# Reordering of the token-phase tail and the expert-phase start: last-group stores of x3 and y, early plan loads, first weight splits

A Trainium2 kernel in raw Bass, reviewed for correctness before it was run.

## The reference

~~~python
import numpy as np
import jax
import jax.numpy as jnp
def _softmax(x, axis=-1):
    return jax.nn.softmax(x, axis=axis)
def _gelu(x):
    return jax.nn.gelu(x, approximate=True)
def _silu(x):
    return jax.nn.silu(x)
def _sigmoid(x):
    return jax.nn.sigmoid(x)
def _layernorm(x, axis=-1, eps=1e-05):
    m = jnp.mean(x, axis=axis, keepdims=True)
    v = jnp.var(x, axis=axis, keepdims=True)
    return (x - m) / jnp.sqrt(v + eps)
def _scatter_add(tgt, idx, src, axis=0):
    return tgt.at[idx].add(src)
def _segment_sum(src, seg, n):
    return jax.ops.segment_sum(src, seg, n)
kernel_name = 'mk_flamingo_gated_d2_seqx_r2_fb4553'
def setup_inputs(seed: int=0):
    np.random.seed(seed)
    _w = jnp.asarray
    def _rec_inputs():
        import jax
        import jax.numpy as jnp
        _rk = jax.random.key(seed)
        x = -0.0001033 + 0.9999 * jax.random.normal(jax.random.fold_in(_rk, 1), (4, 2048, 512), jnp.float32)
        _lenS = 2048 - jax.random.randint(jax.random.fold_in(_rk, 7), (4,), 0, max(1, 2048 // 4) + 1, jnp.int32)
        _lenS2 = 77 - jax.random.randint(jax.random.fold_in(_rk, 8), (4,), 0, max(1, 77 // 4) + 1, jnp.int32)
        _ctx_1024P = jax.random.normal(jax.random.fold_in(_rk, 11), (4, 16, 512), jnp.float32)
        _ctx_1024c = jax.random.dirichlet(jax.random.fold_in(_rk, 511), 0.3 * jnp.ones((16,), jnp.float32), (4, 77))
        _ctx_1024t = jnp.einsum('bsk,bkd->bsd', _ctx_1024c, _ctx_1024P)
        _ctx_1024t = _ctx_1024t * jax.lax.rsqrt(jnp.mean(jnp.square(_ctx_1024t)) + 1e-12) * 0.953939
        ctx_1024 = -0.000292821 + 1.00034 * (_ctx_1024t + 0.3 * jax.random.normal(jax.random.fold_in(_rk, 611), (4, 77, 512), jnp.float32))
        _validS = jnp.arange(2048)[None, :] < _lenS[:, None]
        _validS2 = jnp.arange(77)[None, :] < _lenS2[:, None]
        _causal = jnp.tril(jnp.ones((2048, 2048), dtype=bool))
        mask_BxS2_bf0 = jnp.logical_not(jnp.ones((4, 77), dtype=bool))
        mask_BxS2_bk1 = jnp.broadcast_to(_validS2[:, :], (4, 77))
        _g = jax.random.normal(jax.random.fold_in(_rk, 9001), (2, 2), jnp.float32)
        _g = jnp.sign(_g) * jnp.maximum(jnp.abs(_g), 1.0) + (_g == 0) * 1.0
        g_xattn = _g[0]
        g_ffn = _g[1]
        return (x, ctx_1024, mask_BxS2_bf0, mask_BxS2_bk1, g_xattn, g_ffn)
    x, ctx_1024, mask_BxS2_bf0, mask_BxS2_bk1, g_xattn, g_ffn = _rec_inputs()
    def _L0_xattn_setup():
        import jax, jax.numpy as jnp
        import numpy as np
        from jax import lax
        B, T, F = (32, 128, 512)
        CONV_UNITS = 1024
        SHORT_UNITS = 1024
        RATE = 4
        key = jax.random.key(seed)
        k1, k2, k3 = jax.random.split(key, 3)
        inputs = jax.random.normal(k1, (B, T, F), dtype=jnp.float32)
        memory = jax.random.normal(k2, (B, CONV_UNITS + SHORT_UNITS, F), dtype=jnp.float32)
        conv_w = jax.random.normal(k3, (RATE, F, F), dtype=jnp.float32) * 0.02
        conv_b = jnp.zeros((F,), dtype=jnp.float32)
        return {'inputs': inputs, 'memory': memory, 'conv_w': conv_w, 'conv_b': conv_b, 'conv_units': CONV_UNITS, 'short_units': SHORT_UNITS, 'rate': RATE}
    _L0_xattn_all = _L0_xattn_setup()
    _L0_xattn_in = {k: v for k, v in _L0_xattn_all.items() if k in ('conv_w', 'conv_b')}
    del _L0_xattn_all
    def _L0_ffn_setup():
        import jax, jax.numpy as jnp
        import numpy as np
        BLOCK_SIZE = 32
        FP6_E2M3_MAX = 7.5
        def _build_fp6_e2m3_grid():
            vals = set()
            for bits in range(64):
                s = bits >> 5 & 1
                e = bits >> 3 & 3
                m = bits & 7
                v = m / 8.0 if e == 0 else (1.0 + m / 8.0) * 2.0 ** (e - 1)
                vals.add(-v if s else v)
            return np.array(sorted(vals), dtype=np.float32)
        _GRID = jnp.asarray(_build_fp6_e2m3_grid())
        def _nearest_on_grid(x, grid):
            idx = jnp.clip(jnp.searchsorted(grid, x), 0, grid.shape[0] - 1)
            idx_lo = jnp.maximum(idx - 1, 0)
            v_hi = grid[idx]
            v_lo = grid[idx_lo]
            return jnp.where(jnp.abs(x - v_lo) <= jnp.abs(x - v_hi), v_lo, v_hi)
        def _mx_quantize(t, eps=1e-30):
            rows, K = t.shape
            blocks = t.reshape(rows, K // BLOCK_SIZE, BLOCK_SIZE)
            scales = jnp.maximum(jnp.max(jnp.abs(blocks), axis=-1) / FP6_E2M3_MAX, eps)
            q = _nearest_on_grid(blocks / scales[..., None], _GRID)
            return (q, scales)
        key = jax.random.key(seed)
        k1, k2, k3 = jax.random.split(key, 3)
        x = jax.random.normal(k1, (8, 4096, 512), dtype=jnp.float32)
        weight = jax.random.normal(k2, (512, 512), dtype=jnp.float32) * 0.02
        bias = jax.random.normal(k3, (512,), dtype=jnp.float32) * 0.02
        return {'x': x, 'weight': weight, 'bias': bias}
    _L0_ffn_all = _L0_ffn_setup()
    _L0_ffn_in = {k: v for k, v in _L0_ffn_all.items() if k in ('weight', 'bias')}
    del _L0_ffn_all
    def _L1_xattn_setup():
        import jax, jax.numpy as jnp
        import numpy as np
        key = jax.random.key(seed)
        ks = jax.random.split(key, 6)
        B, P, Q, D_IN, D_H = (8, 1024, 1024, 512, 512)
        passage = jax.random.normal(ks[0], (B, P, D_IN), dtype=jnp.float32)
        question = jax.random.normal(ks[1], (B, Q, D_IN), dtype=jnp.float32)
        rep = jax.random.normal(ks[2], (B, Q, D_H), dtype=jnp.float32)
        p_mask = jnp.zeros((B, P), dtype=bool)
        q_mask = jax.random.randint(ks[3], (B, Q), 0, 2).astype(bool)
        limit = np.sqrt(6.0 / (D_IN + D_H))
        U_w = jax.random.uniform(ks[4], (D_H, D_IN), dtype=jnp.float32, minval=-limit, maxval=limit)
        D_param = jnp.ones((1, D_H), dtype=jnp.float32)
        return {'passage': passage, 'p_mask': p_mask, 'question': question, 'q_mask': q_mask, 'rep': rep, 'U_w': U_w, 'D_param': D_param}
    _L1_xattn_all = _L1_xattn_setup()
    _L1_xattn_in = {k: v for k, v in _L1_xattn_all.items() if k in ('U_w', 'D_param')}
    del _L1_xattn_all
    def _L1_ffn_setup():
        import jax, jax.numpy as jnp
        import numpy as np
        N_EXPERTS = 8
        CAP_FACTOR = 1.25
        BATCH, SEQ, DMODEL, DFF = (4, 1024, 512, 2048)
        key = jax.random.key(seed)
        k0, k1, k2, k3 = jax.random.split(key, 4)
        x = jax.random.normal(k0, (BATCH, SEQ, DMODEL), dtype=jnp.float32)
        Wr = jax.random.normal(k1, (DMODEL, N_EXPERTS), dtype=jnp.float32) * 0.02
        W1 = jax.random.normal(k2, (N_EXPERTS, DMODEL, DFF), dtype=jnp.float32) * 0.02
        W2 = jax.random.normal(k3, (N_EXPERTS, DFF, DMODEL), dtype=jnp.float32) * 0.02
        return {'x': x, 'Wr': Wr, 'W1': W1, 'W2': W2}
    _L1_ffn_all = _L1_ffn_setup()
    _L1_ffn_in = {k: v for k, v in _L1_ffn_all.items() if k in ('Wr', 'W1', 'W2')}
    del _L1_ffn_all
    return {'x': x, 'ctx_1024': ctx_1024, 'mask_BxS2_bf0': mask_BxS2_bf0, 'mask_BxS2_bk1': mask_BxS2_bk1, 'g_xattn': g_xattn, 'g_ffn': g_ffn, 'L0_xattn_conv_w': _L0_xattn_in['conv_w'], 'L0_xattn_conv_b': _L0_xattn_in['conv_b'], 'L0_ffn_weight': _L0_ffn_in['weight'], 'L0_ffn_bias': _L0_ffn_in['bias'], 'L1_xattn_U_w': _L1_xattn_in['U_w'], 'L1_xattn_D_param': _L1_xattn_in['D_param'], 'L1_ffn_Wr': _L1_ffn_in['Wr'], 'L1_ffn_W1': _L1_ffn_in['W1'], 'L1_ffn_W2': _L1_ffn_in['W2']}
def reference(x, ctx_1024, mask_BxS2_bf0, mask_BxS2_bk1, g_xattn, g_ffn, L0_xattn_conv_w, L0_xattn_conv_b, L0_ffn_weight, L0_ffn_bias, L1_xattn_U_w, L1_xattn_D_param, L1_ffn_Wr, L1_ffn_W1, L1_ffn_W2):
    import jax
    import jax.numpy as jnp
    def _L0_xattn_ref(inputs, memory, conv_w, conv_b, conv_units, short_units, rate):
        import jax, jax.numpy as jnp
        import numpy as np
        from jax import lax
        B, T, F = (32, 128, 512)
        CONV_UNITS = 1024
        SHORT_UNITS = 1024
        RATE = 4
        b, t, f = inputs.shape
        conv_mem = memory[:, :conv_units]
        short_mem = memory[:, -short_units:]
        old_memory = short_mem[:, :t]
        compression = lax.conv_general_dilated(old_memory, conv_w, window_strides=(rate,), padding='VALID', dimension_numbers=('NWC', 'WIO', 'NWC')) + conv_b
        tc = compression.shape[1]
        new_short = jnp.concatenate([short_mem[:, t:], inputs], axis=1)
        new_conv = jnp.concatenate([conv_mem[:, tc:], compression], axis=1)
        return jnp.concatenate([new_conv, new_short], axis=1)
    def _L0_ffn_ref(x, weight, bias):
        import jax, jax.numpy as jnp
        import numpy as np
        BLOCK_SIZE = 32
        FP6_E2M3_MAX = 7.5
        def _build_fp6_e2m3_grid():
            vals = set()
            for bits in range(64):
                s = bits >> 5 & 1
                e = bits >> 3 & 3
                m = bits & 7
                v = m / 8.0 if e == 0 else (1.0 + m / 8.0) * 2.0 ** (e - 1)
                vals.add(-v if s else v)
            return np.array(sorted(vals), dtype=np.float32)
        _GRID = jnp.asarray(_build_fp6_e2m3_grid())
        def _nearest_on_grid(x, grid):
            idx = jnp.clip(jnp.searchsorted(grid, x), 0, grid.shape[0] - 1)
            idx_lo = jnp.maximum(idx - 1, 0)
            v_hi = grid[idx]
            v_lo = grid[idx_lo]
            return jnp.where(jnp.abs(x - v_lo) <= jnp.abs(x - v_hi), v_lo, v_hi)
        def _mx_quantize(t, eps=1e-30):
            rows, K = t.shape
            blocks = t.reshape(rows, K // BLOCK_SIZE, BLOCK_SIZE)
            scales = jnp.maximum(jnp.max(jnp.abs(blocks), axis=-1) / FP6_E2M3_MAX, eps)
            q = _nearest_on_grid(blocks / scales[..., None], _GRID)
            return (q, scales)
        batch_shape = x.shape[:-1]
        in_features = x.shape[-1]
        x2 = x.astype(jnp.float32).reshape(-1, in_features)
        w2 = weight.astype(jnp.float32)
        xq, xs = _mx_quantize(x2)
        wq, ws = _mx_quantize(w2)
        xd = (xq * xs[..., None]).reshape(x2.shape)
        wd = (wq * ws[..., None]).reshape(w2.shape)
        out = xd @ wd.T + bias
        return out.reshape(*batch_shape, -1)
    def _L1_xattn_ref(passage, p_mask, question, q_mask, rep, U_w, D_param):
        import jax, jax.numpy as jnp
        import numpy as np
        Up = jax.nn.relu(jnp.einsum('bpi,hi->bph', passage, U_w))
        Uq = jax.nn.relu(jnp.einsum('bqi,hi->bqh', question, U_w))
        Uq = D_param[0] * Uq
        scores = jnp.einsum('bph,bqh->bpq', Up, Uq)
        scores = jnp.where(q_mask[:, None, :], -jnp.inf, scores)
        alpha = jax.nn.softmax(scores, axis=2)
        return jnp.einsum('bpq,bqh->bph', alpha, rep)
    def _L1_ffn_ref(x, Wr, W1, W2):
        import jax, jax.numpy as jnp
        import numpy as np
        N_EXPERTS = 8
        CAP_FACTOR = 1.25
        BATCH, SEQ, DMODEL, DFF = (4, 1024, 512, 2048)
        B, S, D = x.shape
        E = W1.shape[0]
        cap = int(CAP_FACTOR * B * S / E)
        t = x.reshape(-1, D)
        probs = jax.nn.softmax(t @ Wr, axis=-1)
        idx = jnp.argmax(probs, axis=-1)
        pmax = jnp.max(probs, axis=-1)
        onehot = jax.nn.one_hot(idx, E, dtype=jnp.int32)
        pos = jnp.sum(jnp.cumsum(onehot, axis=0) * onehot, axis=-1) - 1
        kept = pos < cap
        flat = idx * cap + jnp.minimum(pos, cap - 1)
        disp = jnp.zeros((E * cap, D), t.dtype).at[flat].add(t * kept[:, None].astype(t.dtype))
        ein = disp.reshape(E, cap, D)
        h = jax.nn.relu(jnp.einsum('ecd,edf->ecf', ein, W1))
        eout = jnp.einsum('ecf,efd->ecd', h, W2).reshape(E * cap, D)
        comb = jnp.where(kept[:, None], eout[flat], t)
        factor = jnp.where(kept, pmax, jnp.ones_like(pmax))
        out = (comb * factor[:, None]).reshape(B, S, D)
        return out
    x = x + jnp.tanh(g_xattn[0]) * _L0_xattn_ref(ctx_1024, _layernorm(x, axis=-1), L0_xattn_conv_w, L0_xattn_conv_b, 1024, 1024, 4)
    x = x + jnp.tanh(g_ffn[0]) * _L0_ffn_ref(_layernorm(x, axis=-1), L0_ffn_weight, L0_ffn_bias)
    x = x + jnp.tanh(g_xattn[1]) * _L1_xattn_ref(_layernorm(x, axis=-1), mask_BxS2_bf0, ctx_1024, mask_BxS2_bk1, ctx_1024, L1_xattn_U_w, L1_xattn_D_param)
    x = x + jnp.tanh(g_ffn[1]) * _L1_ffn_ref(_layernorm(x, axis=-1), L1_ffn_Wr, L1_ffn_W1, L1_ffn_W2)
    return x
_drawn_inputs = setup_inputs
def setup_inputs(seed=0):
    import zlib
    import numpy as np
    out = dict(_drawn_inputs(seed))
    spreads = {'g_ffn': (-1.0, 0.6), 'L0_xattn_conv_b': (0.0, 0.556), 'L1_xattn_D_param': (1.0, 0.2)}
    factors = {}
    for name, (base, spread) in spreads.items():
        noise = np.random.default_rng([zlib.crc32(name.encode()), seed]).standard_normal(out[name].shape)
        drawn = base * np.exp(spread * noise) if base else spread * noise
        out[name] = jnp.asarray(drawn.astype(out[name].dtype))
    for name, factor in factors.items():
        out[name] = (out[name] * factor).astype(out[name].dtype)
    return out
~~~

## The kernel before

This version passed the check below.

Parts that the change does not touch are left out, as marked.

~~~python
import math
from contextlib import ExitStack
import concourse.bass as bass
from concourse import mybir
F32 = mybir.dt.float32
F32R = mybir.dt.float32r
BF16 = mybir.dt.bfloat16
FP8 = mybir.dt.float8e4
I32 = mybir.dt.int32
U8 = mybir.dt.uint8
ALU = mybir.AluOpType
ACT = mybir.ActivationFunctionType
AX = mybir.AxisListType
P = 128
EPS = 1e-5
def ds(start, size):
    return bass.ds(start, size)
def flamingo_two_layers(nc, x, ctx, kmask, g_xattn, g_ffn, conv_w, conv_b, ffn_w, ffn_b, u_w, d_param,
                        wr, w1, w2, out):
    B, S, D = x.shape
    L = ctx.shape[1]
    E, _, F = w1.shape
    RATE = conv_w.shape[0]
    KB = D // P
    T = 4
    G = T * P
    NG = B * S // G
    NQ = S // G
    N = B * S
    HALF = S // 2
    TC = (L - RATE) // RATE + 1
    CW = TC * RATE
    KEEP_A = HALF - TC
    BLK = 32
    NB = D // BLK
    CAP = int(1.25 * N / E)
    CT = CAP // P
    NC = E * CT
    CH = 2
    CN = CH * P
    FB = F // P
    KT = CAP // P
    MAXU = 2 * E
    MAXC = E * ((KT - 1) // CH)
    CI = MAXC + 8
    BEHIND = 2
    FQ = 4
    NF = FB // FQ
    RING = 8
    assert NQ == 4 and KB == 4 and B * TC <= P and D == 512 and CAP % CN == 0 and KT == 10 and MAXU <= MAXC
    comp_d = nc.dram_tensor("comp_d", [B * TC, D], F32, kind="Internal").ap()
    uq_d = nc.dram_tensor("uq_d", [B, P, 2 * KB * L], F32, kind="Internal").ap()
    cx_d = nc.dram_tensor("cx_d", [B, L, 2 * D], F32, kind="Internal").ap()
    t_d = nc.dram_tensor("t_d", [N + 1, D], F32, kind="Internal").ap()
    x3_d = nc.dram_tensor("x3_d", [N + 1, D], F32, kind="Internal").ap()
    slot_d = nc.dram_tensor("slot_d", [P * NC, 2], F32, kind="Internal").ap()
# ... lines 57 to 59 left out
    with top:
        def mem(stack):
            return lambda name, shape, dt: stack.enter_context(nc.sbuf_tensor(name, shape, dt))
        def sem(name):
            return top.enter_context(nc.semaphore(name))
# ... lines 65 to 70 left out
        bank = [top.enter_context(nc.psum_tensor(f"bank{i}", [P, 512], F32)) for i in range(8)]
# ... lines 72 to 80 left out
        def tb(name, shape, dt):
            size = math.prod(shape[1:]) * {F32: 4, F32R: 4, I32: 4, BF16: 2, FP8: 1}[dt]
            smalls_size[0] += -(-size // 32) * 32
            return tok.enter_context(nc.sbuf_tensor(name, shape, dt))
# ... lines 85 to 120 left out
        with nc.sbuf_tensor("stage", [P, RING, 2, D], F32) as stage:
# ... lines 122 to 124 left out
        with nc.sbuf_tensor("cw_a", [P, RATE // 2, KB, D], F32) as cw_a:
# ... lines 126 to 132 left out
        X = tb("X", [P, T * T, D], F32)
        LATE = NG - 2
# ... lines 135 to 146 left out
        LN = 2 * T + 1
# ... lines 148 to 164 left out
        STAGES = 6
        STEPS = NG + STAGES - 1
        def final(g):
            return isinstance(g, int) and g == NG - 1
        def groups(t):
# ... lines 170 to 180 left out
        with setup:
# ... lines 182 to 226 left out
            CXP = 6
            CXN = -(-KB * B // CXP)
            DVE_STEPS = ["zero", *[f"xst{b}" for b in range(B)], *[f"xmv{b}" for b in range(B)],
# ... lines 230 to 235 left out
            PE_STEPS = [*[f"xcT{k}" for k in range(KB)], "comp", *[f"wd{k}" for k in range(KB)],
# ... lines 237 to 239 left out
            ACT_STEPS = ["xln", "xrs", "onesr", *[f"us{k}" for k in range(KB)], "unm", "umean", *[f"wd{k}" for k in range(KB)],
# ... lines 241 to 243 left out
            bank_of = {f"{name}{n}": at for name, banks in
                       (("xcT", (1, 2, 1, 2)), ("wd", (1, 2, 6, 0)), ("uw", (3, 4, 5, 7)), ("cxT", (6, 0, 3)), ("uq", (4, 5, 6, 0)))
                       for n, at in enumerate(banks)}
            bank_of.update({"comp": 7, "keysum": 7, "wrsum": 7, "anyk": 7, "cwr": 5})
            POOL_STEPS = 14
# ... lines 249 to 260 left out
        junk_d = tb("junk_d", [P, T, D], F32)
        x3 = tb("x3", [P, 2 * T, D], F32)
        tt = tb("tt", [P, T, D], F32)
        y = tb("y", [P, T, D], F32)
        with nc.sbuf_tensor("plan_room", [P, 1536], F32) as plan_room:
# ... lines 266 to 287 left out
        def scratch(n):
            at = taken[0]
            taken[0] = at + n
            assert taken[0] <= 1536 - P
            return plan[:, at:at + n]
        tot = scratch(E)
        steps = scratch(KT - 1)
# ... lines 295 to 305 left out
        PLANNED, UNITS_PLANNED = 29, 21
        c_one, c_tot, c_v, c_io = (sem("c_" + n) for n in ("one", "tot", "v", "io"))
        tok.close()
        exp = ExitStack()
        with exp:
            eb = mem(exp)
            inT = eb("inT", [P, KB, 2, CN], F32R)
            inT_hi, inT_lo = inT[:, :, 0, :], inT[:, :, 1, :]
            slots = eb("slots", [P, NC, 2], F32)
            eb("stage_room", [P, RING, 2, D], F32)
            w1_hi = eb("w1_hi", [P, KB, F], F32R)
# ... lines 317 to 322 left out
            with nc.sbuf_tensor("part", [P, 2, CN], F32) as part:
# ... lines 324 to 326 left out
            with nc.sbuf_tensor("hT_lo", [P, 4, CN], F32R) as hT_lo:
# ... lines 328 to 360 left out
            def w2_block(f):
                return stage[:, f % RING, 1, :]
            def load(eng, ap, top_value, least=0):
                return nc.values_load(ap, engines=[eng.engine], min_val=least, max_val=top_value)
            def expert_units(eng, e):
                begin = load(eng, unit_first[:, ds(e, 1)], MAXU)
                end = load(eng, unit_first[:, ds(e + 1, 1)], MAXU, 1)
                return begin, end
            def expert_chunks(eng, e):
                begin = load(eng, chunk_first[:, ds(e, 1)], MAXC)
                last = load(eng, chunk_last[:, ds(e, 1)], MAXC)
                return begin, last
            def experts_on_sync(sp):
                def load_weights(e, done=0, end=FB):
# ... lines 375 to 385 left out
            def experts_on_gpsimd(pool, last_y):
# ... lines 387 to 390 left out
                def put(src, idx, s):
                    pool.indirect_dma_start(out=of, out_offset=bass.IndirectOffsetOnAxis(ap=idx, axis=0),
                                            in_=src, in_offset=None, bounds_check=N - 1,
                                            oob_is_err=False).then_inc(s, 16)
                def split_w1(e):
                    for f in range(FB):
                        pool.wait_ge(e_h1, e * FB + f + 1)
                        settled(pool)
                        fs = slice(f * P, f * P + P)
                        pool.tensor_tensor(w1_lo[:, :, fs], w1_block(f), w1_hi[:, :, fs].bitcast(F32),
                                           ALU.subtract).then_inc(e_split[f % RING], 1)
                def chunk_inputs(c):
                    at = load(pool, chunk_col[:, ds(c, 1)], NC - CH)
                    pool.tensor_copy(idx_t[:, :], slots[:, ds(at, CH), 0].bitcast(I32)).then_inc(e_it, 1)
                    pool.wait_ge(e_it, c + 1)
                    settled(pool)
                    for i in range(CH):
                        fetch(tg[:, i, :], t_d, idx_t[:, i:i + 1], e_gt)
                def unit_inputs(u):
                    at = load(pool, unit_col[:, ds(u, 1)], NC - 1)
                    pool.tensor_copy(idx_tu[:, :], slots[:, ds(at, 1), 0].bitcast(I32)).then_inc(u_it, 1)
                    pool.wait_ge(u_it, u + 1)
                    settled(pool)
                    fetch(tgu[:, :], t_d, idx_tu[:, 0:1], u_gt)
                def unit(u):
                    pool.wait_ge(u_T, u + 1)
                    settled(pool)
                    unit_inputs(u + 1)
                    pool.wait_ge(u_out, u + 1)
                    settled(pool)
                    put(obu[:, :], idx_xu[:, 0:1], u_sc)
                    pool.wait_ge(u_sc, (u + 1) * 16)
                    settled(pool)
                    at = load(pool, unit_col[:, ds(u, 1)], NC - 1)
                    pool.tensor_copy(idx_xu[:, :], slots[:, ds(at, 1), 0].bitcast(I32)).then_inc(u_ix, 1)
                    pool.tensor_copy(gpu[:, :], slots[:, ds(at, 1), 1]).then_inc(u_ix, 1)
                    pool.wait_ge(u_ix, (u + 1) * 2)
                    settled(pool)
                    fetch(xgu[:, :], x3_d, idx_xu[:, 0:1], u_gx)
                def chunk(c):
                    pool.wait_ge(e_T, c + 1)
# ... lines 432 to 435 left out
                    for i in range(CH):
                        put(ob[:, i, :], idx_x[:, i:i + 1], e_sc)
                    pool.wait_ge(e_sc, (c + 1) * (16 * CH))
                    settled(pool)
                    at = load(pool, chunk_col[:, ds(c, 1)], NC - CH)
                    pool.tensor_copy(idx_x[:, :], slots[:, ds(at, CH), 0].bitcast(I32)).then_inc(e_ix, 1)
                    pool.tensor_copy(gp[:, :], slots[:, ds(at, CH), 1]).then_inc(e_ix, 1)
                    pool.wait_ge(e_ix, (c + 1) * 2)
                    settled(pool)
                    for i in range(CH):
                        fetch(xg[:, i, :], x3_d, idx_x[:, i:i + 1], e_gx)
                pool.memset(idx_x[:, :], N).then_inc(e_ini, 1)
                pool.memset(idx_xu[:, :], N).then_inc(e_ini, 1)
                pool.memset(obu[:, :], 0.0).then_inc(e_ini, 1)
                pool.wait_ge(c_v, UNITS_PLANNED)
                pool.wait_ge(e_slots, 16)
                pool.wait_ge(s_t, 16 * NG)
                unit_inputs(0)
                last_y()
                pool.wait_ge(c_v, PLANNED)
                chunk_inputs(0)
                pool.wait_ge(s_x3, 16 * NG)
                pool.wait_ge(s_y, 16 * NG)
                pool.memset(ob[:, :, :], 0.0).then_inc(e_ini, 1)
                pool.wait_ge(e_ini, 4)
                with pool.Fori(0, E - 1) as e:
                    begin, end = expert_units(pool, e)
                    with pool.Fori(begin, end) as u:
                        unit(u)
                    first_c, last_c = expert_chunks(pool, e)
                    with pool.Fori(first_c, last_c) as c:
                        chunk(c)
                    chunk(last_c)
                    split_w1(e + 1)
                begin, end = expert_units(pool, E - 1)
                with pool.Fori(begin, end) as u:
                    unit(u)
                first_c, all_c = expert_chunks(pool, E - 1)
# ... lines 474 to 488 left out
            def experts_on_scalar(act):
                def chunk_inputs(c):
# ... lines 491 to 493 left out
                    for i in range(CH):
                        act.activation(inT_hi[:, :, i * P:i * P + P], tbk[i][:, :].rearrange("p (k c) -> p k c", k=KB),
                                       ACT.Copy).then_inc(e_ih, 1)
                def unit_inputs(u):
                    act.wait_ge(u_T, u + 1)
                    act.activation(uT_hi[:, :, :], unit_tb[:, :].rearrange("p (k c) -> p k c", k=KB),
                                   ACT.Copy).then_inc(u_ih, 1)
                def first_high(which, f):
# ... lines 502 to 506 left out
                    else:
                        act.wait_ge(v_x3, T * (NG - T + f // T + 1))
                        act.activation(w2_hi[:, f, :], w2_block(f), ACT.Copy).then_inc(e_h2, 1)
                def split_high(e, f, last):
# ... lines 511 to 520 left out
                def unit(u, opening=False):
# ... lines 522 to 536 left out
                    turned(2)
                    unit_inputs(u + 1)
                    turned(3)
                    if opening:
# ... lines 541 to 545 left out
                        if following is not None and f > BEHIND:
                            split_high(following, f - BEHIND - 1, c)
                        act.wait_ge(e_sum, c * FB + f + 1)
                        if f >= 4:
                            act.wait_ge(e_m2, c * FB + f - 3)
                        act.activation(hT_hi[:, f % 4, :], hb[f % 4][:, 0:CN], ACT.Relu).then_inc(e_hh, 1)
                    chunk_inputs(c + 1)
                    if following is not None:
                        for f in range(FB - BEHIND - 1, FB):
                            split_high(following, f, c)
                def experts():
                    act.sem_inc(u_h, NF)
                    for f in range(RING + 2, RING + 4):
                        first_high(1, f)
                        first_high(2, f)
                    unit_inputs(0)
                    for f in range(RING + 4, FB):
                        first_high(1, f)
                        first_high(2, f)
                    act.wait_ge(c_v, PLANNED)
                    act.wait_ge(s_y, 16 * NG)
                    act.wait_ge(s_t, 16 * NG)
                    begin, end = expert_units(act, 0)
                    with act.Fori(begin, end) as u:
                        unit(u, True)
                    act.sem_inc(e_ih, CH)
                    first_c, last_c = expert_chunks(act, 0)
                    with act.Fori(first_c, last_c) as c:
                        chunk(c)
                    chunk(last_c, 1)
                    with act.Fori(1, E - 1) as e:
                        begin, end = expert_units(act, e)
                        with act.Fori(begin, end) as u:
                            unit(u)
                        first_c, last_c = expert_chunks(act, e)
                        with act.Fori(first_c, last_c) as c:
                            chunk(c)
                        chunk(last_c, e + 1)
                    begin, end = expert_units(act, E - 1)
                    with act.Fori(begin, end) as u:
                        unit(u)
                    first_c, all_c = expert_chunks(act, E - 1)
# ... lines 588 to 590 left out
            def experts_on_tensor(pe):
# ... lines 592 to 676 left out
                            weights(e, f)
                            if f == 0:
                                pe.wait_ge(e_il, (c + 1) * CH)
                            first_product(f)
                        if f == FB:
                            pe.wait_ge(u_out, end + 1)
                            pe.wait_ge(u_il, end + 1)
                            turn_chunk(c + 1)
                        if f >= BEHIND:
                            pe.wait_ge(e_hl, c * FB + FB + f - BEHIND + 1)
                            if f == BEHIND:
                                pe.wait_ge(e_out, c + 1)
                            second_product(f - BEHIND)
                pe.sem_inc(u_tr, NF)
                pe.sem_inc(u_m2, NF)
                turn_unit(0)
                pe.wait_ge(c_v, PLANNED)
                begin, end = expert_units(pe, 0)
                first_c, last_c = expert_chunks(pe, 0)
                with pe.Fori(begin, end) as u:
                    unit(0, u, None)
                pe.wait_ge(o_il, end * CH)
                settled(pe)
                pe.sem_inc(e_T, 1)
                with pe.Fori(first_c, last_c) as c:
                    chunk(0, c, end)
                chunk(0, last_c, end)
                with pe.Fori(1, E - 1) as e:
                    begin, end = expert_units(pe, e)
                    first_c, last_c = expert_chunks(pe, e)
                    with pe.Fori(begin, end) as u:
                        unit(e, u, first_c)
                    with pe.Fori(first_c, last_c) as c:
                        chunk(e, c, end)
                    chunk(e, last_c, end)
                begin, end = expert_units(pe, E - 1)
                first_c, all_c = expert_chunks(pe, E - 1)
                with pe.Fori(begin, end) as u:
                    unit(E - 1, u, first_c)
                with pe.Fori(first_c, all_c) as c:
                    chunk(E - 1, c, end)
            def experts_on_vector(dve):
                def chunk_inputs(c):
                    for i in range(CH):
                        dve.wait_ge(e_ih, c * CH + i + 1)
                        dve.tensor_tensor(inT_lo[:, :, i * P:i * P + P], tbk[i][:, :].rearrange("p (k c) -> p k c", k=KB),
                                          inT_hi[:, :, i * P:i * P + P].bitcast(F32), ALU.subtract).then_inc(e_il, 1)
                def unit_inputs(u):
                    dve.wait_ge(u_ih, u + 1)
                    dve.tensor_tensor(uT_lo[:, :, :], unit_tb[:, :].rearrange("p (k c) -> p k c", k=KB),
# ... lines 727 to 731 left out
                LAG = BEHIND + 2
# ... lines 733 to 737 left out
                def unit(u, opening=False):
# ... lines 739 to 745 left out
                    turned(2)
                    unit_inputs(u + 1)
                    turned(3)
                    if opening:
# ... lines 750 to 755 left out
                def chunk(c, following=None):
# ... lines 757 to 774 left out
                    if following is not None:
                        for f in range(FB - LAG, FB):
                            split_w2(following, f)
                def first_low(which, f):
                    fs = slice(f * P, f * P + P)
                    if which == 1:
                        dve.wait_ge(e_h1, f + 1)
                        dve.wait_ge(p_cs, NG)
                        dve.tensor_tensor(w1_lo[:, :, fs], w1_block(f), w1_hi[:, :, fs].bitcast(F32),
                                          ALU.subtract).then_inc(e_split[f % RING], 1)
                    else:
                        for s, value in ((a_sq, T * NG), (a_sd, T * LATE), (s_x3, 16 * (NG - 1)), (s_x3, 16 * NG))[f // T:][:1]:
                            dve.wait_ge(s, value)
                        if f // T >= 2:
                            dve.wait_ge(a_tt, T * (NG + f // T - 3))
                            dve.wait_ge(g_y, T * (NG + f // T - 3))
                        split_w2(0, f)
                def experts():
                    dve.sem_inc(u_hl, NF)
                    dve.sem_inc(u_out, 1)
                    dve.sem_inc(e_out, 1)
                    for f in range(RING // 2, RING):
                        first_low(1, f)
                        first_low(2, f)
                    unit_inputs(0)
                    for f in range(RING, FB):
                        first_low(1, f)
                        first_low(2, f)
                    begin, end = expert_units(dve, 0)
                    with dve.Fori(begin, end) as u:
                        unit(u, True)
                    dve.sem_inc(e_hl, FB)
                    dve.sem_inc(e_il, CH)
                    first_c, last_c = expert_chunks(dve, 0)
                    with dve.Fori(first_c, last_c) as c:
                        chunk(c)
                    chunk(last_c, 1)
                    with dve.Fori(1, E - 1) as e:
                        begin, end = expert_units(dve, e)
                        with dve.Fori(begin, end) as u:
                            unit(u)
                        first_c, last_c = expert_chunks(dve, e)
                        with dve.Fori(first_c, last_c) as c:
                            chunk(c)
                        chunk(last_c, e + 1)
                    begin, end = expert_units(dve, E - 1)
                    with dve.Fori(begin, end) as u:
                        unit(u)
                    first_c, all_c = expert_chunks(dve, E - 1)
                    with dve.Fori(first_c, all_c) as c:
                        chunk(c)
                return first_low, experts
        token_block = ExitStack()
        block = token_block.enter_context(nc.Block())
        @block.sync
        def _(sp):
            def rows(r0, n):
                return xf[ds(r0, n), :]
            def load_group(b, q):
# ... lines 834 to 843 left out
                m0, m1 = m // 16 * 16 - 16 * (m % 16 == 0), m + (P - m) // 16 * 16 - 16 * ((P - m) % 16 == 0)
                last_rows = lambda at, n: rows(r + shift + G - P + at, n)
                rest = {1: lambda at, n: comp_d[ds(b * TC + at - m, n), :],
                        3: lambda at, n: ctx.rearrange("b l d -> (b l) d")[ds(b * L + at - m, n), :]}.get(q, last_rows)
                for at, end, source in ((0, m0, last_rows), (m0, m, last_rows), (m, m1, rest), (m1, P, rest)):
                    sp.dma_start(xs[at:end, T - 1, :], source(at, end - at)).then_inc(s_xs, 16)
                wait(sp, s_x, 16 * g)
                settled(sp)
                if not isinstance(g, int) or g >= T:
                    wait(sp, v_x3, T * (g - 3))
                    settled(sp)
                sp.dma_start(X[:, q * T:q * T + T, :], rows(r, G).rearrange("(j p) d -> p j d", p=P)).then_inc(s_x, 16)
# ... lines 856 to 897 left out
            sp.dma_start(t_d[N:N + 1, :], zrow).then_inc(w_init, 16)
            sp.dma_start(x3_d[N:N + 1, :], zrow).then_inc(w_init, 16)
            sp.wait_ge(k_pool, POOL_STEPS)
            sp.dma_start(slot_d.rearrange("(p c) w -> p (c w)", p=P),
# ... lines 902 to 934 left out
        def _(pool):
            def scatter_slots(g):
                wait(pool, v_flat, g + 1)
                settled(pool)
                for j in range(T):
                    pool.indirect_dma_start(
                        out=slot_d, out_offset=bass.IndirectOffsetOnAxis(ap=flat[:, j:j + 1], axis=0),
                        in_=pay[:, j, :], in_offset=None, bounds_check=P * NC - 1, oob_is_err=False).then_inc(s_slot, 16)
            def y_of(g):
                wait(pool, v_ys, 3 * (g + 1))
                wait(pool, s_y, 16 * g)
                settled(pool)
                for j in range(T):
                    pool.tensor_scalar(y[:, j:j + 1, :], x3[:, ds((g % 2) * T + j, 1), :], y_sc[:, j:j + 1], y_nb[:, j:j + 1],
                                       ALU.mult, ALU.add).then_inc(g_y, 1)
            def body(z, a, b, c, d, e, beside=None):
                if a is not None:
# ... lines 952 to 1037 left out
        def _(act):
# ... lines 1039 to 1071 left out
            def body(z, a, b, c, d, e, beside=(None, None)):
# ... lines 1073 to 1101 left out
                if e is not None:
                    er = e * G
                    xe = (e % 2) * T
                if d is not None:
                    wait(act, v_sm, 3 * d + 2)
                    settled(act)
                    for j in range(T):
                        act.activation(al[:, j, :], p_sc[:, j, :], ACT.Exp, bias=nbx[:, j:j + 1],
                                       scale=rs_c[:, ds((d % T) * T + j, 1)], accum_out=ssm[:, j:j + 1]).then_inc(a_al, 1)
                if final(d):
                    chances()
                if d is not None:
# ... lines 1114 to 1117 left out
                if a is not None:
                    rstd("b", a)
                    wait(act, v_ln["b"], LN * (a + 1))
                    wait(act, p_bt, T * a)
                    normed("b", n1, lambda j: X[:, ds((a % T) * T + j, 1), :], a_n1)
                if not final(d):
                    chances()
                if e is not None:
                    wait(act, v_ys, 3 * e + 1)
                    wait(act, s_t, 16 * e)
                    settled(act)
                    for j in range(T):
                        act.activation(tt[:, j, :], x3[:, ds(xe + j, 1), :], ACT.Identity, bias=nb_d[:, j:j + 1],
                                       scale=rs_d[:, j:j + 1]).then_inc(a_tt, 1)
                    wait(act, a_tt, T * (e + 1))
                    act.dma_start(t_d[ds(er, G), :].rearrange("(j p) e -> p j e", p=P), tt[:, :, :]).then_inc(s_t, 16)
                    if d is not None:
                        wait(act, v_x3, T * d + 1)
                    act.dma_start(x3_d[ds(er, G), :].rearrange("(j p) e -> p j e", p=P),
                                  x3[:, ds(xe, T), :]).then_inc(s_x3, 16)
                up(0)
                if final(e):
                    for f in range(2):
                        high(1, f + RING)
                        high(2, f + RING)
                if e is not None:
                    wait(act, g_y, T * (e + 1))
                    act.dma_start(of[ds(er, G), :].rearrange("(j p) e -> p j e", p=P), y[:, :, :]).then_inc(s_y, 16)
                if b is not None:
                    squares(lambda j: X[:, ds((b % T) * T + j, 1), :], b, sum_c, nm_c, sq_c, a_sq, v_x2, a_mc, junk)
                if final(c):
                    for f in range(RING // 2):
                        high(2, f)
                up(1)
                if final(c):
                    for f in range(RING // 2, RING):
                        high(2, f)
                if b is not None:
                    rstd_of_squares("c", b, sq_c, a_sq, rs_c[:, ds((b % T) * T, T)])
                if c is not None:
                    wait(act, p_lt, c + 1)
# ... lines 1159 to 1173 left out
                if z is not None and opening:
                    rstd("a", z)
                for j in range(T):
                    second_hi(j)
                if c is not None:
                    wait(act, p_cs, c + 1)
                    wait(act, p_cr, c)
                    act.activation(sT[:, :], b_s[0:L, :], ACT.Identity, bias=maskb[:, ds(c, 1)]).then_inc(a_st, 1)
                if final(c):
                    high(1, 0)
                if final(d):
                    for f in range(1, RING):
                        high(1, f)
                if late(d):
                    rstd_late(d)
                elif d is not None:
                    squares(lambda j: x3[:, ds((d % 2) * T + j, 1), :], d, sum_d, nm_d, sq_d, a_sd, v_x3, a_md, junk_d)
                    rstd_of_squares("d", d, sq_d, a_sd, rs_d[:, :])
            act.wait_ge(l_gate, 32)
            act.activation(gates[:, :], g_raw[:, :], ACT.Tanh).then_inc(k_gates, 1)
            act.preload_act_table_set("natural_log_exp_and_others")
            act.wait_ge(k_pool, POOL_STEPS)
            act.wait_ge(k_dve, dve_at[f"xmv{B - 1}"])
            act.activation(xln[:, :], xmv[:, :, 1], ACT.Ln, bias=eps[0:CW, :]).then_inc(k_act, 1)
            act.wait_ge(k_act, act_at["xln"])
            act.activation(xrs[:, :], xln[:, :], ACT.Exp, scale=-0.5).then_inc(k_act, 1)
            body(*groups(0))
            act.wait_ge(ready, 1)
            act.activation(onesr[:, :], onesf[:, :], ACT.Copy).then_inc(k_act, 1)
            act.wait_ge(l_uf, 16)
            for k in range(KB):
# ... lines 1205 to 1249 left out
        def _(pe):
# ... lines 1251 to 1260 left out
            def body(z, a, b, c, d, e, beside=None):
# ... lines 1262 to 1272 left out
                def attend(j):
# ... lines 1274 to 1282 left out
                    if j >= 2:
                        wait(pe, v_x3, T * d + j - 1)
                    elif c is not None:
                        wait(pe, v_cl, T * c + j + 1)
# ... lines 1287 to 1331 left out
                def turn_second(j):
# ... lines 1333 to 1337 left out
                    if d is not None and j < 2:
                        wait(pe, v_x3, T * d + 3 + j)
                    if c is not None and j >= 2:
                        wait(pe, v_ul, KB * c + 1 + j)
# ... lines 1342 to 1487 left out
        def _(dve):
# ... lines 1489 to 1531 left out
            def body(z, a, b, c, d, e, beside=(None, None, None)):
# ... lines 1533 to 1546 left out
                def add_attention(j):
                    if d is None:
                        return
                    if j == 0:
                        wait(dve, v_scf, d + 1)
                        wait(dve, a_md, min(d, LATE) if isinstance(d, int) else d)
                        if not isinstance(d, int) or d >= 2:
                            wait(dve, s_x3, 16 * (d - 1))
                            wait(dve, g_y, T * (d - 1))
                    wait(dve, p_co, T * d + j + 1)
                    xb = tile_of(d, j).rearrange("p o d -> p (o d)")
                    dve.scalar_tensor_tensor(out=x3[:, ds((d % 2) * T + j, 1), :].rearrange("p o d -> p (o d)"),
                                             in0=o_banks[j % 2][:, :], scalar=scf[:, j:j + 1], in1=xb,
                                             op0=ALU.mult, op1=ALU.add, accum_out=sum_d[:, j:j + 1]).then_inc(v_x3, 1)
                def positions():
                    if e is None:
# ... lines 1563 to 1573 left out
                def scale_of_y():
                    if e is None:
                        return
                    if late(e):
                        wait(dve, a_tt, T * e)
                        wait(dve, g_y, T * e)
                        dve.scalar_tensor_tensor(out=nb_d[:, :], in0=ln["b"][1][:, :, 0], scalar=-1.0, in1=rs_d[:, :],
                                                 op0=ALU.mult, op1=ALU.mult).then_inc(v_ys, 1)
# ... lines 1582 to 1587 left out
                def routed():
# ... lines 1589 to 1594 left out
                    slots_of(e)
                def late_stats(j, at=NG - 1):
                    if not isinstance(d, int) or d != at:
                        return
                    wait(dve, v_x3, T * d + j + 1)
                    settled(dve)
                    dve.bn_stats(ln["b"][0][:, j, :], x3[:, (d % 2) * T + j, :]).then_inc(v_sd, 1)
                def late_means():
                    for j in range(T):
# ... lines 1604 to 1626 left out
                def first_scale():
# ... lines 1628 to 1636 left out
                    dve.tensor_tensor(a_m[:, :], rs[:, :], mg[:, ds(rz, T)], ALU.mult).then_inc(s, 1)
                    wait(dve, s, at + 1)
                    dve.tensor_tensor(a_sc[:, :], a_m[:, :], ng[:, ds(rz, T)], ALU.add).then_inc(s, 1)
                    dve.scalar_tensor_tensor(out=nb[:, :], in0=mv[:, :, 0], scalar=-1.0, in1=a_m[:, :],
# ... lines 1641 to 1762 left out
                if d is not None:
# ... lines 1764 to 1781 left out
                    dve.tensor_tensor(counts[:, :], counts[:, :], ohs[:, :], ALU.add).then_inc(v_oh, 1)
                if final(c):
                    for j in range(T):
                        late_stats(j, LATE)
# ... lines 1786 to 1887 left out
            def chain(instruction):
                instruction.then_inc(c_v, 1)
                n[0] += 1
                dve.wait_ge(c_v, n[0])
            dve.wait_ge(c_tot, 1)
            by = lambda v, n: v.rearrange("o (a b) -> o a b", b=n)
# ... lines 1894 to 1918 left out
            for i in (1, 0):
                span = (E - 1) * CI
                hit_i = by(hit[:, i * span:i * span + span], CI)
                at_i = first[:, i * (E + 1) + 1:i * (E + 1) + E]
                moved_i = moved[:, i * CI:i * CI + CI]
                chain(dve.tensor_tensor(hit_i, cidx.unsqueeze(1).to_broadcast([1, E - 1, CI]),
                                        at_i.unsqueeze(2).to_broadcast([1, E - 1, CI]), ALU.is_ge))
                chain(dve.tensor_tensor(hit_i, hit_i, coef[:, i * (E - 1):(i + 1) * (E - 1)].unsqueeze(2)
                                        .to_broadcast([1, E - 1, CI]), ALU.mult))
                chain(dve.tensor_reduce(moved_i, hit[:, i * span:i * span + span].rearrange("o (e c) -> o c e", c=CI),
                                        AX.X, ALU.add))
                if i == 1:
                    chain(dve.scalar_tensor_tensor(out=moved_i, in0=cidx, scalar=shift0[:, 0:1], in1=moved_i,
                                                   op0=ALU.add, op1=ALU.add))
                    chain(dve.tensor_scalar(unit_col, moved_i, float(NC - 1), None, ALU.min))
                    chain(dve.tensor_copy(unit_first, first[:, E + 1:2 * E + 2]))
                    assert n[0] == UNITS_PLANNED
                    for f in range(RING // 2):
                        low(1, f)
                        if f >= 2:
                            low(2, f)
                else:
                    chain(dve.scalar_tensor_tensor(out=moved_i, in0=cidx, scalar=float(CH), in1=moved_i,
                                                   op0=ALU.mult, op1=ALU.add))
                    chain(dve.tensor_scalar(chunk_col, moved_i, float(NC - CH), None, ALU.min))
            chain(dve.tensor_copy(chunk_first, first[:, 0:E + 1]))
            chain(dve.tensor_scalar(chunk_last[:, 0:E - 1], first[:, 1:E], -1.0, None, ALU.add))
            chain(dve.tensor_copy(chunk_last[:, E - 1:E], first[:, E:E + 1]))
            assert n[0] == PLANNED
            experts()
        token_block.close()
_INS = ["x", "ctx_1024", "mask_BxS2_bk1", "g_xattn", "g_ffn", "L0_xattn_conv_w", "L0_xattn_conv_b",
        "L0_ffn_weight", "L0_ffn_bias", "L1_xattn_U_w", "L1_xattn_D_param", "L1_ffn_Wr", "L1_ffn_W1", "L1_ffn_W2"]
def kernel(**inputs):
# ... lines 1953 to 1958 left out
    for name in _INS:
        a = _np.ascontiguousarray(inputs[name])
        arrays[f"in_{name}_dram"] = a
        args.append(nc.dram_tensor(f"in_{name}_dram", a.shape, _mybir.dt.from_np(a.dtype), kind="ExternalInput").ap())
    shape = tuple(inputs["x"].shape)
    args.append(nc.dram_tensor("out_0_dram", shape, _mybir.dt.float32, kind="ExternalOutput").ap())
# ... lines 1965 to 1968 left out
~~~

## The change

The change shortens the passage from the last token group to the first expert unit. ScalarE stores the late x3 groups as soon as their statistics are finished, and it defers the last y store until after the first unit's inputs, so it no longer stalls on GpSimd in the last step. GpSimd, ScalarE and TensorE read their unit plan values as soon as `UNITS_PLANNED` is reached. VectorE splits weight blocks 4 to 7 in the gap after the unit plan instead of at the head of `experts()`.

~~~diff
--- before.py
+++ after.py
@@ -405,10 +405,11 @@
                     pool.wait_ge(e_it, c + 1)
                     settled(pool)
                     for i in range(CH):
                         fetch(tg[:, i, :], t_d, idx_t[:, i:i + 1], e_gt)
-                def unit_inputs(u):
-                    at = load(pool, unit_col[:, ds(u, 1)], NC - 1)
+                def unit_inputs(u, at=None):
+                    if at is None:
+                        at = load(pool, unit_col[:, ds(u, 1)], NC - 1)
                     pool.tensor_copy(idx_tu[:, :], slots[:, ds(at, 1), 0].bitcast(I32)).then_inc(u_it, 1)
                     pool.wait_ge(u_it, u + 1)
                     settled(pool)
                     fetch(tgu[:, :], t_d, idx_tu[:, 0:1], u_gt)
@@ -447,11 +448,12 @@
                 pool.memset(idx_x[:, :], N).then_inc(e_ini, 1)
                 pool.memset(idx_xu[:, :], N).then_inc(e_ini, 1)
                 pool.memset(obu[:, :], 0.0).then_inc(e_ini, 1)
                 pool.wait_ge(c_v, UNITS_PLANNED)
+                at = load(pool, unit_col[:, ds(0, 1)], NC - 1)
                 pool.wait_ge(e_slots, 16)
                 pool.wait_ge(s_t, 16 * NG)
-                unit_inputs(0)
+                unit_inputs(0, at)
                 last_y()
                 pool.wait_ge(c_v, PLANNED)
                 chunk_inputs(0)
                 pool.wait_ge(s_x3, 16 * NG)
@@ -557,16 +559,20 @@
                     act.sem_inc(u_h, NF)
                     for f in range(RING + 2, RING + 4):
                         first_high(1, f)
                         first_high(2, f)
+                    act.wait_ge(c_v, UNITS_PLANNED)
+                    begin, end = expert_units(act, 0)
                     unit_inputs(0)
+                    act.wait_ge(g_y, T * NG)
+                    act.dma_start(of[ds((NG - 1) * G, G), :].rearrange("(j p) e -> p j e", p=P),
+                                  y[:, :, :]).then_inc(s_y, 16)
                     for f in range(RING + 4, FB):
                         first_high(1, f)
                         first_high(2, f)
                     act.wait_ge(c_v, PLANNED)
                     act.wait_ge(s_y, 16 * NG)
                     act.wait_ge(s_t, 16 * NG)
-                    begin, end = expert_units(act, 0)
                     with act.Fori(begin, end) as u:
                         unit(u, True)
                     act.sem_inc(e_ih, CH)
                     first_c, last_c = expert_chunks(act, 0)
@@ -688,11 +694,12 @@
                                 pe.wait_ge(e_out, c + 1)
                             second_product(f - BEHIND)
                 pe.sem_inc(u_tr, NF)
                 pe.sem_inc(u_m2, NF)
+                pe.wait_ge(c_v, UNITS_PLANNED)
+                begin, end = expert_units(pe, 0)
                 turn_unit(0)
                 pe.wait_ge(c_v, PLANNED)
-                begin, end = expert_units(pe, 0)
                 first_c, last_c = expert_chunks(pe, 0)
                 with pe.Fori(begin, end) as u:
                     unit(0, u, None)
                 pe.wait_ge(o_il, end * CH)
@@ -792,11 +799,8 @@
                 def experts():
                     dve.sem_inc(u_hl, NF)
                     dve.sem_inc(u_out, 1)
                     dve.sem_inc(e_out, 1)
-                    for f in range(RING // 2, RING):
-                        first_low(1, f)
-                        first_low(2, f)
                     unit_inputs(0)
                     for f in range(RING, FB):
                         first_low(1, f)
                         first_low(2, f)
@@ -1130,18 +1134,19 @@
                         act.activation(tt[:, j, :], x3[:, ds(xe + j, 1), :], ACT.Identity, bias=nb_d[:, j:j + 1],
                                        scale=rs_d[:, j:j + 1]).then_inc(a_tt, 1)
                     wait(act, a_tt, T * (e + 1))
                     act.dma_start(t_d[ds(er, G), :].rearrange("(j p) e -> p j e", p=P), tt[:, :, :]).then_inc(s_t, 16)
-                    if d is not None:
-                        wait(act, v_x3, T * d + 1)
-                    act.dma_start(x3_d[ds(er, G), :].rearrange("(j p) e -> p j e", p=P),
-                                  x3[:, ds(xe, T), :]).then_inc(s_x3, 16)
+                    if not final(e):
+                        if d is not None:
+                            wait(act, v_x3, T * d + 1)
+                        act.dma_start(x3_d[ds(er, G), :].rearrange("(j p) e -> p j e", p=P),
+                                      x3[:, ds(xe, T), :]).then_inc(s_x3, 16)
                 up(0)
                 if final(e):
                     for f in range(2):
                         high(1, f + RING)
                         high(2, f + RING)
-                if e is not None:
+                if e is not None and not final(e):
                     wait(act, g_y, T * (e + 1))
                     act.dma_start(of[ds(er, G), :].rearrange("(j p) e -> p j e", p=P), y[:, :, :]).then_inc(s_y, 16)
                 if b is not None:
                     squares(lambda j: X[:, ds((b % T) * T + j, 1), :], b, sum_c, nm_c, sq_c, a_sq, v_x2, a_mc, junk)
@@ -1185,8 +1190,10 @@
                     for f in range(1, RING):
                         high(1, f)
                 if late(d):
                     rstd_late(d)
+                    act.dma_start(x3_d[ds(d * G, G), :].rearrange("(j p) e -> p j e", p=P),
+                                  x3[:, ds((d % 2) * T, T), :]).then_inc(s_x3, 16)
                 elif d is not None:
                     squares(lambda j: x3[:, ds((d % 2) * T + j, 1), :], d, sum_d, nm_d, sq_d, a_sd, v_x3, a_md, junk_d)
                     rstd_of_squares("d", d, sq_d, a_sd, rs_d[:, :])
             act.wait_ge(l_gate, 32)
@@ -1932,9 +1939,9 @@
                                                    op0=ALU.add, op1=ALU.add))
                     chain(dve.tensor_scalar(unit_col, moved_i, float(NC - 1), None, ALU.min))
                     chain(dve.tensor_copy(unit_first, first[:, E + 1:2 * E + 2]))
                     assert n[0] == UNITS_PLANNED
-                    for f in range(RING // 2):
+                    for f in range(RING):
                         low(1, f)
                         if f >= 2:
                             low(2, f)
                 else:
~~~

## The check

The check is the build for the chip, then a run in the instruction-level simulator with its race detector on. The run must end, and the outputs must be finite and agree with the reference within bounds. The ways it can end:

A. it passes
B. a data race: two accesses to the same memory (SBUF, PSUM or DRAM) that nothing orders, a PSUM bank conflict among them
C. a semaphore race: a wait that different increments can meet, or an increment or clear that is not ordered with a wait and can change what the wait sees
D. deadlock or hang: instructions wait on each other for ever, whether the build finds the cycle, the simulator stops, or the run times out
E. NaN or inf turns up in an output or on the way
F. wrong values: finite, but they differ from the reference by more than the check allows
G. a read of memory that was never written or still holds another tile's data, or an access out of bounds
H. the build refuses the kernel: no space, an operand or instruction that the hardware rules do not allow, or a check of the builder such as low-precision accumulation
I. the chip stops the program with an error

## The review, before the run

Numbers: N = 8192, G = 512, NG = 16, LATE = 14, T = 4. Stage d runs one step ahead of e.

**x3 stores and `s_x3` (highest risk).** The definition of `late` is not shown, but the code fixes it.
- VectorE waits on `a_md` for `min(d, LATE)`, and `first_low` waits on `a_sd` for only `T * LATE`.
- Under `final(c)`, `late_stats(j, LATE)` runs for d = 14. So groups 14 and 15 both skip `squares` and take the `late(d)` branch.
- The new store sits in that branch and is issued for d = 14 and d = 15. The old store is removed only by `if not final(e)`, that is, for e = 15.
- Group 14 is therefore stored twice: 14a at the end of step 18 and 14b in the e part of step 19.

`s_x3` now runs: group 13 reaches 224, 14a 240, 14b 256, group 15 272. Every wait still assumes a total of 256.
- **14a against 14b.** Both write the same rows of `x3_d`. Just before 14b, ScalarE waits on `v_x3 >= T * d + 1`. That follows VectorE's `wait(dve, s_x3, 16 * (d - 1))` = 224, which covers group 13 and not 14a. No visible wait orders the two writes. The Trainium skill's DMA page says a shared queue does not order completion.
- **Step 19, `s_x3 >= 224`.** Groups 13 and 14a can both be in flight on one semaphore, so increments of 14a can stand in for those of 13. VectorE then overwrites half 1 of x3, which group 13's store reads. Previously `wait(act, v_x3, T * d + 1)` kept the stores of the running steps apart.
- **`first_low(2, 8..11)`, 240.** These blocks appear to overlay half 0 of x3. The wait no longer covers 14b, which reads that half.
- **`first_low(2, 12..15)`, 256.** These blocks appear to overlay half 1. The wait no longer covers group 15's store.
- **GpSimd `s_x3 >= 16 * NG`.** By its count alone it can pass before group 15's rows of `x3_d` have landed, and the residual fetch reads those rows.

One mitigation is that t_d's last store is issued later on the same ScalarE queue, and `s_t` is awaited before the first unit. Whether that helps depends on how lenient the detector is about a shared queue. The old code already had store 15 possibly outstanding at the wait for 240, so such leniency is possible.

**Source data of the new store.** `late_stats` waits on `v_x3`, and `rstd_late` presumably waits on the resulting means, so x3[d] is complete. Safe.

**y store.** `s_y` gets 15 stores in the body and one in `experts()`, 16 in all. `y_of(15)` waits for 16 * 15, and the new store waits for `g_y >= T * NG`. GpSimd's `last_y()` follows only `unit_inputs(0)` there, so there is no cycle. Safe.

**Early plan loads.** `unit_col` and `unit_first` are both written before c_v reaches `UNITS_PLANNED`, and all three engines wait for it. The `slots` copy still follows `e_slots` and `s_t`. Chunk values are still loaded after `PLANNED`. Safe.

**VectorE blocks 4 to 7.** ScalarE splits high(2, 4..7) in step 18 and high(1, 1..7) in step 19, so `e_h1` and `e_h2` can be met. `a_sd >= T * LATE` is met. ScalarE's blocks 10 and 11 need ring slots 2 and 3, which the same loop releases. `PLANNED` comes later, but nothing in this loop waits for it. No deadlock. Each block is still split once, so the `e_split` counts are unchanged.

**Shapes, numerics.** Slices match the earlier stores. Values should be right under benign timing, because 14a and 14b carry identical bytes.

Least trusted: the new `act.dma_start(x3_d[ds(d * G, G), :]...` under `if late(d)`, paired with `if not final(e)`. A guard of `late(e)` on the old store, or `final(d)` on the new one, would restore 16 stores.

A 31%, B 38%, C 23%, D 2%, E 1%, F 3%, G 1%, H 1%, I 0%

Forecast: B.

## The result

The version failed with a semaphore race.

~~~text
SemaphoreRace: DVE (I-12351) waits for semaphore $112 s_x3 >= 224, which can be met by Activation (I-3150) (incremented it to 224) and also by Activation (I-3199) (incremented it to 240): on hardware the wait may pass after either.
~~~

## The repair

A later version passed the same check. Against the failing version:

~~~diff
--- before.py
+++ after.py
@@ -1185,23 +1185,25 @@
                     wait(act, p_cr, c)
                     act.activation(sT[:, :], b_s[0:L, :], ACT.Identity, bias=maskb[:, ds(c, 1)]).then_inc(a_st, 1)
                 if final(c):
                     high(1, 0)
                 if final(d):
                     for f in range(1, RING):
                         high(1, f)
                 if late(d):
                     rstd_late(d)
-                    act.dma_start(x3_d[ds(d * G, G), :].rearrange("(j p) e -> p j e", p=P),
-                                  x3[:, ds((d % 2) * T, T), :]).then_inc(s_x3, 16)
                 elif d is not None:
                     squares(lambda j: x3[:, ds((d % 2) * T + j, 1), :], d, sum_d, nm_d, sq_d, a_sd, v_x3, a_md, junk_d)
                     rstd_of_squares("d", d, sq_d, a_sd, rs_d[:, :])
+                if final(d):
+                    act.wait_ge(v_x3, T * NG)
+                    act.dma_start(x3_d[ds(d * G, G), :].rearrange("(j p) e -> p j e", p=P),
+                                  x3[:, ds((d % 2) * T, T), :]).then_inc(s_x3, 16)
             act.wait_ge(l_gate, 32)
             act.activation(gates[:, :], g_raw[:, :], ACT.Tanh).then_inc(k_gates, 1)
             act.preload_act_table_set("natural_log_exp_and_others")
             act.wait_ge(k_pool, POOL_STEPS)
             act.wait_ge(k_dve, dve_at[f"xmv{B - 1}"])
             act.activation(xln[:, :], xmv[:, :, 1], ACT.Ln, bias=eps[0:CW, :]).then_inc(k_act, 1)
             act.wait_ge(k_act, act_at["xln"])
             act.activation(xrs[:, :], xln[:, :], ACT.Exp, scale=-0.5).then_inc(k_act, 1)
             body(*groups(0))
~~~

## Which parts matter

Each of these was run through the same check:

- only the part of the repair at lines 1194 to 1195 (from `act.dma_start(x3_d[ds(d * G, G), :].rearrange("(j p) e -> p j e", p=P)`) of the failing version: deadlocked ("DeadlockException: Deadlock detected! / simulate(): machine quiescent with 5 timeline(s) still parked — deadlock: /   core 0 I-12584: parked on SemWait { wait: SyncWait { sync_type: semaphore, id: 112, ant_name: Some("s_x3"), wait_mode: sem_ge_imm, wait_value: Some(256), wait_reg: None }, receive_overhead_ns: 11 }")
- only the part of the repair at lines 1199 to 1199 (from `act.wait_ge(l_gate, 32)`) of the failing version: failed with a semaphore race, as before

## Why

**The fault.** The change adds a store of x3 under `if late(d):` and removes the old store only with `if not final(e):`. The two guards cover different groups. `late` holds for d = 14 and d = 15, as `LATE = NG - 2` and `late_stats(j, LATE)` suggest; its definition is left out. Group 14 is therefore stored twice, once early and once in the e part of the next step.

**The arithmetic.** Stage d is one group ahead of stage e. In the step with d = 14 and e = 13, ScalarE issues group 13's store in the e part. That is the fourteenth store, so `s_x3` goes to 14 * 16 = 224. At the end of the same step it issues the new store of group 14, the fifteenth, which takes `s_x3` to 240.

In the next step d = 15, and VectorE executes `wait(dve, s_x3, 16 * (d - 1))`, which is 224. Neither increment is ordered after that wait. These match the message: a wait for 224 that the increment to 224 and the increment to 240 can both meet.

**Why the old code was clean here.** Its store of group 14 sat behind `wait(act, v_x3, T * d + 1)` with d = 15, that is, 61. VectorE makes that increment only after its wait for 224 has passed. The increment to 240 could not start before the wait was met. The new store follows `rstd_late(d)` at the end of the step with d = 14, and nothing shown makes it wait for what VectorE does in the next step, where d = 15.

So the message comes from the lost gate on the increment to 240. The double store makes a second error: 17 stores and a final value of 272, where the waits assume 256.

**The repair.** It has two parts, and the runs show that both are needed.
- Removing the store under `late(d)` takes away the early, ungated increment. Alone it leaves stores for groups 0 to 14, so `s_x3` ends at 240. `pool.wait_ge(s_x3, 16 * NG)` and `first_low(2, f)` for f from 12 need 256. The store they need no longer exists in the program, so this is not a cycle. The run deadlocked on a wait for 256; the excerpt does not name the engine.
- Adding the store under `if final(d):` alone leaves the early store of group 14 in place. That run raced as before.

Together they give group 14 one store, gated in the e part, and group 15 one store at the end of its d step. The total is 16 stores and 256. This cures the fault at 224: the increment to 240 again follows VectorE's wait.

`act.wait_ge(v_x3, T * NG)` holds the last store until all four tiles of group 15 are written. A repair without that line was not run. The store in the failing version already followed `rstd_late(d)`, so whether the line is needed is open.

The moved y store, the early plan loads and the moved weight splits stay in the version that passes. They have nothing to do with the fault.

**Not settled.** In the repaired version groups 14 and 15 are both stored in the step with d = 15, and `first_low` waits for 240. The check accepts this; what orders that wait is not visible. The runs also do not show whether two writes of group 14's rows would have been reported later as a data race.

## On a chip

It could do harm. The Trainium skill's "DMA: Bandwidth & Descriptors" says that two DMAs in flight on one semaphore can let a wait pass before the earlier one has landed, so VectorE could overwrite the half of x3 that group 13's store still reads and corrupt those rows of `x3_d`. Whether the two stores really overlap in time on hardware is not shown by any run.

## The review in hindsight

The review named the cause but chose another letter. It counted group 13 to 224 and the early store of group 14 to 240, and wrote of the wait for 224 that "increments of 14a can stand in for those of 13". That is the tool's message, yet it gave C 23% and B 38%.

The step that went wrong was ranking the two writes of group 14's rows first. The wait for 224 stands in VectorE's `add_attention` before the first write of group 15. The second store of group 14 waits for `v_x3`, which comes after that write. The ambiguous wait is thus reached before the second write can be issued, so it was the likelier first report. The review also allowed for a leniency because of the wait for 240, although it had itself noted that the old gate kept the stores apart at the wait for 224. The old code gated the increment to 240 behind that wait, and the new code does not.

One proposed remedy has a flaw. "A guard of `late(e)` on the old store" restores 16 stores but keeps the early store of group 14, and with it the pair of increments at 224 (not run). Its other remedy, `final(d)` on the new store, is in substance the repair.

## What to carry to other kernels

When a DMA is moved earlier, find the wait that stood before its old place and ask which earlier semaphore wait it kept apart from this increment. A correct total is not enough: for a wait on a middle value, check whether the next increment can arrive before that wait has passed while the earlier DMA is still in flight. When one guard adds a store and another removes one, list the groups each guard covers and add up the increments; here the guards gave 17 stores where 16 were meant, and the first part of the repair alone gave 15 and left a wait for 256 unmet.
